# A change to a kernel

A Trainium2 kernel in raw Bass. Each change is traced through the code before it is run; then its result is given, and at the end why.

## The inputs

From the reference program:

~~~python
kernel_name = 'mk_conv_attn_hybrid_d2_conv_nhwc128_a3e8ec'
~~~

The reference program's inputs, by name, type and shape:

~~~text
x: float32 [8, 56, 56, 128]
L0_conv_w_in: float32 [128, 128]
L0_conv_b_in: float32 [128]
L0_conv_dw_w: float32 [128, 1, 3, 3]
L0_conv_dw_b: float32 [128]
L0_conv_bn_g: float32 [128]
L0_conv_bn_b: float32 [128]
L0_conv_bn_m: float32 [128]
L0_conv_bn_v: float32 [128]
L0_conv_w_off: float32 [128, 72]
L0_conv_b_off: float32 [72]
L0_conv_w_msk: float32 [128, 36]
L0_conv_b_msk: float32 [36]
L0_conv_w_out: float32 [128, 128]
L0_conv_b_out: float32 [128]
L0_conv_ln1_g: float32 [128]
L0_conv_ln1_b: float32 [128]
L0_conv_w_fc1: float32 [128, 512]
L0_conv_b_fc1: float32 [512]
L0_conv_w_fc2: float32 [512, 128]
L0_conv_b_fc2: float32 [128]
L0_conv_ln2_g: float32 [128]
L0_conv_ln2_b: float32 [128]
L0_conv_gamma1: float32 [128]
L0_conv_gamma2: float32 [128]
L1_attn_Wq: float32 [128, 128]
L1_attn_Wk: float32 [128, 128]
L1_attn_Wv: float32 [128, 128]
L1_ffn_router_w: float32 [128, 8]
L1_ffn_router_b: float32 [8]
L1_ffn_expert_w: float32 [8, 128, 128]
L1_ffn_expert_b: float32 [8, 128]
~~~

## The kernel

This version passes the check below. Parts that the changes do not touch are left out, as marked.

~~~python
from contextlib import ExitStack
import concourse.bass as bass
from concourse import mybir
F32 = mybir.dt.float32
I32 = mybir.dt.int32
U32 = mybir.dt.uint32
ALU = mybir.AluOpType
ACT = mybir.ActivationFunctionType
AX = mybir.AxisListType
C = 128
IMG = 56
PAD = IMG + 2
TOK = IMG * IMG
ROWS = 8
CH = ROWS * IMG
NJ = IMG // ROWS
TT = 112
NT = CH // TT
G = 4
# ... lines 20 to 24 left out
BLK = 7
SLOTS2 = 7
TABLES = 3
LEAD = 8
FIRST = 1
PRIMED = 16
RING = 4
HID = 4 * C
NH = HID // C
NE = 8
NEG = -1.0e30
PT_BANKS = (6, 3)
EXPERT_BANKS = ((4, 5), (6, 1))
MAGIC = 1597463007.0
class Steps:
    def __init__(self, eng, sem):
        self.eng, self.sem, self.n = eng, sem, 0
    def did(self, ins):
        ins.then_inc(self.sem, 1)
        self.n += 1
        return ins
    def wait(self):
        self.eng.wait_ge(self.sem, self.n)
    def restart(self):
        self.wait()
        self.eng.sem_clear(self.sem)
        self.n = 0
def per_parity(j):
    return (NJ + 1) // 2 if j % 2 == 0 else NJ // 2
def build(nc, x, w, consts, out):
    N = x.shape[0]
    NTOK = N * TOK
    TILES = NTOK // 128
    SLOTS = TILES // BLK
    PAIR_TILES = 2 * TOK // 128
    PAIRS = N // 2
# ... lines 61 to 67 left out
    def sb(name, shape, dt=F32):
        return ctx.enter_context(nc.sbuf_tensor(name, shape, dt))
    def sem(name):
        return ctx.enter_context(nc.semaphore(name))
    with ctx:
        bank = [ctx.enter_context(nc.psum_tensor(f"bank{i}", [128, 512], F32)) for i in range(8)]
        ident = sb("ident", [128, 128])
# ... lines 75 to 101 left out
        lower = sb("lower", [TT, NE * NE])
# ... lines 103 to 107 left out
        idx_s = sb("idx_s", [TT, 2, NT * GP], U32)
        wts_s = sb("wts_s", [TT, 2, NT * GP * CORNERS])
# ... lines 110 to 116 stand in the diff
        st = sb("st", [128, BLK, 6])
        mv = sb("mv", [128, BLK, 2])
        nwt = sb("nwt", [128, 6, BLK])
        seed = sb("seed", [128, BLK], I32)
# ... lines 121 to 131 left out
        t1 = sb("t1", [TT, NT, C])
# ... lines 133 to 136 left out
        gate = sb("gate", [TT, NT, NE])
# ... lines 138 to 140 left out
        arena = sb("arena", [128, NJ * CH])
        S = arena[0:TT, :].rearrange("p (c n) -> p c n", c=NJ)
        ng = NT * GP
        pos, above, low, frac, my = (
            arena[0:TT, 2 * ng * k:2 * ng * (k + 1)].rearrange("p (a e) -> p a e", a=2) for k in range(5))
        rnd = arena[0:TT, 10 * ng:12 * ng].bitcast(I32).rearrange("p (a e) -> p a e", a=2)
        spot = arena[0:TT, 12 * ng:13 * ng]
        msk = arena[0:TT, 13 * ng:14 * ng]
# ... lines 149 to 154 stand in the diff
        x_in = [sem(f"x_in{i}") for i in range(2)]
        table_out = [sem(f"table_out{i}") for i in range(2)]
# ... lines 157 to 161 left out
        gathered = [sem(f"gathered{i}") for i in range(RING)]
# ... lines 163 to 185 left out
        y_turned = sem("y_turned")
# ... lines 187 to 206 left out
        p_made = sem("p_made")
        p_turned = sem("p_turned")
        pT_kept = [sem(f"pT_kept{i}") for i in range(2)]
# ... lines 210 to 213 left out
        xmT_kept = sem("xmT_kept")
        route_made = sem("route_made")
        route_shifted = sem("route_shifted")
# ... lines 217 to 222 stand in the diff
        o_made = sem("o_made")
        dve_steps = sem("dve_steps")
        SC, SH, TMP = 0, 1, 2
        BG, BB, BM, BV, DB = 4, 5, 6, 7, 8
        table_v = table.rearrange("(n y x g) d -> n y x g d", n=TABLES, y=POS, x=POS, g=G)
# ... lines 228 to 241 left out
        def primed(eng, sems):
            for x_ in sems:
                eng.sem_inc(x_, FIRST)
# ... lines 245 to 252 left out
            return [0, 1] if j == 0 else [j + 1] if j + 1 < NJ else []
# ... lines 254 to 264 stand in the diff
                fixed = isinstance(p, int)
                for n in range(SLOTS2):
                    s = p * SLOTS2 + n
                    att = not (fixed and p == 0 and n == 0)
                    fronts = [2 * n + LEAD + h for h in range(2)]
# ... lines 270 to 302 stand in the diff
        def _(sp):
# ... lines 304 to 307 left out
            with nc.allow_non_contiguous_dma("constants"):
                const(ident[:, :], consts["ident"])
# ... lines 310 to 350 left out
            for n in range(1, TABLES):
                sp.dma_start(table_v[n].rearrange("y x g d -> x y (g d)"),
# ... lines 353 to 359 stand in the diff
                    for c in turned_in(j1):
                        sp.wait_ge(f_turned, FIRST + i1 * NJ + max(c - 1, 0))
                        sp.sem_inc(passed, 1)
# ... lines 363 to 365 left out
                for c in turned_in(j):
                    sp.wait_ge(f_proj_kept, FIRST + i * NJ + c + 1)
                    sp.sem_inc(passed, 1)
                    sp.dma_start(proj_d[c % 2].rearrange("(t p) c -> p t c", p=TT), proj[:, c % 2])\
                        .then_inc(proj_out[c % 2], 16)
                for c in turned_in(j):
                    sp.wait_ge(proj_out[c % 2], (i * per_parity(c) + c // 2) * 16 + 16)
                    sp.sem_inc(passed, 1)
# ... lines 374 to 380 left out
                sp.sem_inc(passed, 1)
# ... lines 382 to 385 left out
                if isinstance(i, int) and i == 0 and j == NJ - 1:
                    image_ready(0)
# ... lines 388 to 393 stand in the diff
                    sp.sem_inc(passed, 1)
                    sp.wait_ge(iw_out[par], PRIMED + (i + 1) * (32 * per_parity(par)))
                    sp.sem_inc(passed, 1)
            def ring_load(p, t):
                r = (p * PAIR_TILES + t) % RING
                sp.wait_ge(ring_free, p * PAIR_TILES + t + 1)
                sp.sem_inc(passed, 1)
                if not (isinstance(p, int) and p * PAIR_TILES + t == 0):
                    sp.wait_ge(iw_in, (p * PAIR_TILES + t) * 32)
                    sp.sem_inc(passed, 1)
                sp.dma_start(idx_r[:, bass.ds(r, 1)].rearrange("p o e -> p (o e)"), idx_t[p * PAIR_TILES + t])\
                    .then_inc(iw_in, 16)
                sp.dma_start(wts_r[:, bass.ds(r, 1)].rearrange("p o e -> p (o e)"), wts_t[p * PAIR_TILES + t])\
                    .then_inc(iw_in, 16)
            def tile(p, n, k):
                t = n * BLK + k + RING
                if isinstance(p, int) and p * PAIR_TILES + t >= TILES:
                    return
                if t == PAIR_TILES // 2:
                    image_ready(2 * p + 1)
# ... lines 414 to 420 stand in the diff
                if not last:
                    sp.dma_start(x1[:, :, :], x_slot[s + 1]).then_inc(xb_in, 16)
                sp.wait_ge(tok_out, PRIMED + s * 16 + 16)
                sp.sem_inc(passed, 1)
                for h in range(2):
                    if not (isinstance(s, int) and s == 0):
                        sp.wait_ge(t1_made, FIRST + s * (2 * NT) + NT * (h - 1))
                        sp.sem_inc(passed, 1)
                    sp.dma_start(tin[:, h], tok_pair[s, h]).then_inc(tok_in[h], 16)
            def experts(i, j, h, s):
                g = i * NJ + j
# ... lines 432 to 438 stand in the diff
            pool.memset(zeros, 0.0).then_inc(zeroed, 1)
            pool.dma_start(gidx[:, :], consts["gidx"]).then_inc(gathered[RING - 1], 16)
            with pool.Fori(0, TILES // RING) as q:
                for r in range(RING):
                    pool.wait_ge(iw_in, q * (RING * 32) + (r + 1) * 32)
                    pool.sem_inc(tile_begun, 1)
                    for e in range(GP):
                        pool.indirect_dma_start(
                            ring[:, r, e * CORNERS:(e + 1) * CORNERS, :].rearrange("p s c -> p (s c)"), None,
                            table, bass.IndirectOffsetOnAxis(ap=idx_r[:, r, e:e + 1], axis=0),
                        ).then_inc(gathered[r], 16)
                        if e == 5:
                            if r:
                                pool.wait_ge(gathered[r - 1], q * (16 * GP) + 16 * GP)
                            else:
                                pool.wait_ge(gathered[RING - 1], q * (16 * GP) + PRIMED)
                            pool.sem_inc(tile_ready, 1)
            pool.wait_ge(gathered[RING - 1], 16 * GP * (TILES // RING) + PRIMED)
            pool.sem_inc(tile_ready, 1)
# ... lines 458 to 466 stand in the diff
                    if c == 0:
                        act.wait_ge(f_convolved, FIRST + i * NJ)
                        act.wait_ge(f_flat, FIRST + i * NJ)
                    act.activation(xpad[:, 1 + ROWS * c:1 + ROWS * (c + 1), 1:1 + IMG],
                                   bank[0][:, 0:CH].rearrange("c (h w) -> c h w", w=IMG), ACT.Copy)\
                        .then_inc(f_padded, 1)
                act.wait_ge(f_convolved, FIRST + i * NJ + j + 1)
# ... lines 474 to 486 stand in the diff
                        .then_inc(x1T_kept, 1)
                for half, (k0, k1) in enumerate(((0, 4), (4, BLK))):
                    cols_ = (k1 - k0) * 128
                    act.wait_ge(fc2_made, FIRST + s * 2 + half)
                    for c in range(NH):
# ... lines 492 to 498 stand in the diff
                act.wait_ge(qkv_made, FIRST + g * 3 + 1)
                act.activation(qT[:, :], bank[1][:, 0:CH], ACT.Copy, scale=float(C) ** -0.5).then_inc(qkv_kept, 1)
                act.wait_ge(qkv_made, FIRST + g * 3 + 2)
                if j == 0:
                    act.wait_ge(pv_made, FIRST + units(i, 0, 0))
                act.activation(kT[:, j], bank[2][:, 0:CH], ACT.Copy).then_inc(qkv_kept, 1)
                act.wait_ge(qkv_made, FIRST + g * 3 + 3)
# ... lines 506 to 522 stand in the diff
                    if q >= 2:
                        act.wait_ge(t1_made, FIRST + qg - 1)
                    for c in range(j + 1):
                        act.activation(S[:, c], S[:, c], ACT.Exp, bias=nmax[:, 0:1],
                                       accum_out=rsum[:, q % 2, c:c + 1]).then_inc(p_made, 1)
                    for c in range(j + 1):
                        if c % 2 == 0:
                            act.wait_ge(p_turned, FIRST + u0 + c + 1)
                            act.wait_ge(pv_made, FIRST + u0 + max(c - 1, 0))
                            act.activation(pT[:, 0], bank[6][0:TT, 0:CH].rearrange("p (t k) -> p t k", t=NT),
# ... lines 533 to 538 stand in the diff
                act.activation(xnT[:, :], bank[0][:, 0:CH], ACT.Copy).then_inc(xmT_kept, 1)
                act.wait_ge(route_shifted, FIRST + g + 1)
# ... lines 541 to 547 stand in the diff
            primed(dve, (f_flat, f_proj_kept, f_logits_read, f_mask_shifted, f_iw_made, y_made, z_kept, x1_made,
                         m_kept, x2_made, xn_made, s_masked, max_made, pT_kept[1], t1_made, xm_made, route_shifted,
                         gate_made, experts_read, o_made))
            def rsqrt(val, n, p, eps, scratch):
                ve, half, y_, a_, b_ = (scratch[0:p, k, 0:n] for k in range(5))
                step.did(dve.tensor_scalar(ve, val, eps, None, ALU.add))
                step.wait()
                step.did(dve.tensor_scalar(half, ve, -0.5, None, ALU.mult))
                step.did(dve.tensor_scalar(seed[0:p, 0:n], ve.bitcast(I32), -0.5, MAGIC, ALU.mult, ALU.add))
# ... lines 557 to 588 left out
            step.did(dve.scalar_tensor_tensor(cols[:, SH:SH + 1], cols[:, TMP:TMP + 1], cols[:, SC:SC + 1],
                                              cols[:, BB:BB + 1], ALU.mult, ALU.add))
            for k in range(P9):
                step.did(dve.tensor_scalar(diag[:, k, :], ident[:, :], dw[:, k:k + 1], None, ALU.mult))
            step.did(dve.tensor_tensor(ln_a[:, :, :], ln_a[:, :, :], gamma[:, :, :], ALU.mult))
            step.did(dve.tensor_tensor(ln_c[:, :, :], ln_c[:, :, :], gamma[:, :, :], ALU.mult))
            for a in range(2):
                step.did(dve.tensor_tensor(grid[:, a], grid[:, a],
                                           b_om[:, a * GP:(a + 1) * GP].unsqueeze(1).broadcast_to([TT, NT, GP]),
                                           ALU.add))
# ... lines 599 to 605 stand in the diff
                    dve.wait_ge(f_projected, FIRST + i * NJ + max(c - 1, 0))
                    dve.tensor_copy(xflat[:, c % 2].rearrange("c (h w) -> c h w", w=IMG),
                                    xpad[:, 1 + ROWS * c:1 + ROWS * (c + 1), 1:1 + IMG]).then_inc(f_flat, 1)
                for c in turned_in(j):
                    dve.wait_ge(f_projected, FIRST + i * NJ + c + 1)
                    if not (isinstance(i, int) and i == 0 and c < 2):
                        dve.wait_ge(table_out[c % 2], (i * per_parity(c) + c // 2) * STORES)
# ... lines 613 to 618 stand in the diff
                for a in range(2):
                    step.did(dve.tensor_tensor(pos[:, a].rearrange("p (t e) -> p t e", t=NT),
                                               lt[:, :, a * GP:(a + 1) * GP], grid[:, a], ALU.add))
                dve.tensor_tensor(msk.rearrange("p (t e) -> p t e", t=NT), lt[:, :, 2 * GP:3 * GP],
                                  b_om[:, 2 * GP:].unsqueeze(1).broadcast_to([TT, NT, GP]), ALU.add)\
# ... lines 624 to 661 left out
                for dy in range(2):
                    step.did(dve.tensor_tensor(corner[:, dy, 1], my[:, dy], frac[:, 0], ALU.mult))
# ... lines 664 to 666 left out
                step.restart()
                dve.sem_inc(f_iw_made, 1)
# ... lines 669 to 694 stand in the diff
                    step.wait()
                    step.did(dve.tensor_tensor(z[:, :, :], z[:, :, :],
                                               ln_c[:, k_].unsqueeze(1).broadcast_to([128, BLK, C]), ALU.add))
                    step.wait()
                keep_z(s * BLK + BLK - 1, BLK - 1)
                dve.wait_ge(z_kept, FIRST + s * BLK + BLK)
                step.did(layer_norm(z, z, BLK, 128, 1e-5))
                step.wait()
                affine(0)
# ... lines 704 to 709 stand in the diff
                                      bank[4 + half][:, 0:(k1 - k0) * C].rearrange("p (k c) -> p k c", c=C),
                                      b_fc2[:, :].unsqueeze(1).broadcast_to([128, k1 - k0, C]), ALU.add)\
                        .then_inc(m_kept, 1)
                dve.wait_ge(m_kept, FIRST + s * 2 + 2)
                step.did(layer_norm(z, z, BLK, 128, 1e-5))
                step.wait()
                affine(1)
# ... lines 717 to 730 stand in the diff
                        dve.wait_ge(s_copied, FIRST + units_below(i, j, q) + c + 1)
                    else:
                        dve.wait_ge(s_made, FIRST + u0 + j + 1)
                        dve.wait_ge(p_turned, FIRST + u0)
                        dve.tensor_tensor(S[:, j], bank[4 + j % 2][0:TT, 0:CH],
                                          causal[:, (NT - 1 - q) * TT:(NT - 1 - q) * TT + CH], ALU.add)\
                            .then_inc(s_masked, 1)
                        dve.wait_ge(s_masked, FIRST + g * NT + q + 1)
                    step.did(dve.tensor_reduce(cmax[:, c:c + 1], S[:, c], AX.X, ALU.max))
                def row_max(q):
                    step.wait()
                    dve.wait_ge(p_made, FIRST + units(i, j, q))
# ... lines 743 to 753 stand in the diff
                            dve.wait_ge(p_turned, FIRST + u0 + c + 1)
                            dve.wait_ge(pv_made, FIRST + u0 + c - 1)
                            dve.tensor_copy(pT[:, 1], bank[3][0:TT, 0:CH].rearrange("p (t k) -> p t k", t=NT))\
                                .then_inc(pT_kept[1], 1)
                        if q + 1 < NT:
                            chunk_max(q + 1, c)
                    if q + 1 < NT:
                        row_max(q + 1)
                    dve.wait_ge(p_made, FIRST + u0 + j + 1)
                    step.did(dve.tensor_reduce(rinv[:, 0:1], rsum[:, q % 2, 0:j + 1], AX.X, ALU.add))
                    step.wait()
                    step.did(dve.reciprocal(rinv[:, 1:2], rinv[:, 0:1]))
                    step.wait()
# ... lines 767 to 772 stand in the diff
                dve.wait_ge(t1_made, FIRST + g * NT + NT)
                dve.wait_ge(xn_turned, FIRST + g + 1)
                layer_norm(t1, xn, NT, TT, 1e-5).then_inc(xm_made, 1)
                dve.wait_ge(route_made, FIRST + g + 1)
                step.did(dve.tensor_tensor(
                    lg[:, :, :], bank[2][0:TT, 0:NT * NE].rearrange("p (t e) -> p t e", e=NE),
                    b_rt[:, :].unsqueeze(1).broadcast_to([TT, NT, NE]), ALU.add))
# ... lines 780 to 785 left out
                dve.wait_ge(route_exp, FIRST + g + 1)
# ... lines 787 to 801 left out
                step.did(dve.scalar_tensor_tensor(
                    gate[:, :, :].rearrange("p t e -> p (t e)"), rank[:, :], 2.0,
                    lg[:, :, :].rearrange("p t e -> p (t e)"), ALU.is_lt, ALU.mult))
                step.wait()
                step.did(dve.tensor_reduce(sred[:, 1], gate[:, :, :], AX.X, ALU.add))
# ... lines 807 to 809 left out
                dve.tensor_tensor(gate[:, :, :], gate[:, :, :],
# ... lines 811 to 836 stand in the diff
                if isinstance(p, int) and 2 * NJ * p + f > N * NJ:
                    p, f = PAIRS, 0
                pe.wait_ge(f_proj_kept, FIRST + turned(p, f))
# ... lines 840 to 846 stand in the diff
                    pe.wait_ge(x_in[c % 2], (i * per_parity(c) + c // 2) * 16 + 16)
                    pe.wait_ge(f_padded, FIRST + i * NJ + c)
                    for t in range(NT):
                        ins = pe.transpose(bank[0][:, t * TT:(t + 1) * TT], xin[:, c % 2, t, :], ident[0:TT, 0:TT])
                    ins.then_inc(f_turned, 1)
                for c in turned_in(j):
                    turn(c)
                for c in turned_in(j):
                    pe.wait_ge(f_flat, FIRST + i * NJ + c + 1)
                    pe.wait_ge(f_proj_kept, FIRST + i * NJ + c)
                    for t in range(NT):
                        ins = pe.matmul(bank[1][0:TT, t * C:(t + 1) * C], xflat[:, c % 2, t * TT:(t + 1) * TT],
                                        w_in[:, :], start=True, stop=True)
                    ins.then_inc(f_projected, 1)
                for k in range(P9):
                    dy, dx = k // 3, k % 3
                    ins = pe.matmul(bank[2 + j % 2][:, 0:CH], diag[:, k, :],
                                    xpad[:, ROWS * j + dy:ROWS * j + dy + ROWS, dx:dx + IMG],
                                    start=(k == 0), stop=(k == P9 - 1))
                ins.then_inc(f_convolved, 1)
                pe.wait_ge(f_hidden, FIRST + i * NJ + j + 1)
                for t in range(NT):
# ... lines 869 to 882 stand in the diff
                for half, (k0, k1) in enumerate(halves):
                    for k in range(k0, k1):
                        ins = pe.transpose(bank[half][:, (k - k0) * 128:(k - k0 + 1) * 128], x1[:, k, :], ident[:, :])
                    ins.then_inc(x1_turned, 1)
                for half, (k0, k1) in enumerate(halves):
                    pe.wait_ge(x1T_kept, FIRST + s * 2 + half + 1)
                    for c in range(NH):
                        pe.wait_ge(hid_kept, FIRST + s * (2 * NH) + max(half * NH + c - 1, 0))
                        pe.matmul(bank[2 + c % 2][:, 0:(k1 - k0) * 128], w_fc1[:, c * C:(c + 1) * C],
                                  x1T[:, k0 * 128:k1 * 128], start=True, stop=True).then_inc(fc1_made, 1)
                    pe.wait_ge(hid_kept, FIRST + s * (2 * NH) + (half + 1) * NH)
                    for k in range(k0, k1):
                        for c in range(NH):
                            ins = pe.matmul(bank[4 + half][:, (k - k0) * C:(k - k0 + 1) * C],
# ... lines 897 to 903 stand in the diff
                for t in range(NT):
                    ins = pe.transpose(bank[0][:, t * TT:(t + 1) * TT], xn[:, t, :], ident[0:TT, 0:TT])
                ins.then_inc(xn_turned, 1)
                pe.wait_ge(xnT_kept, FIRST + g + 1)
                pe.matmul(bank[1][:, 0:CH], wq[:, :], xnT[:, :], start=True, stop=True).then_inc(qkv_made, 1)
                pe.matmul(bank[2][:, 0:CH], wk[:, :], xnT[:, :], start=True, stop=True).then_inc(qkv_made, 1)
                for t in range(NT):
# ... lines 911 to 918 stand in the diff
                    if c < 2:
                        pe.wait_ge(s_masked, FIRST + g * NT + q)
                    if j:
                        pe.wait_ge(s_copied, FIRST + units_below(i, j, q) + max(c - 1, 0))
                    pe.matmul(bank[4 + c % 2][0:TT, 0:CH], qT[:, q * TT:(q + 1) * TT], kT[:, c],
                              start=True, stop=True).then_inc(s_made, 1)
                def turn(q, c):
                    pe.wait_ge(p_made, FIRST + units(i, j, q) + c + 1)
                    pe.wait_ge(pT_kept[c % 2], FIRST + units_of(c % 2, i, j, q) + c // 2)
                    for t in range(NT):
# ... lines 929 to 938 stand in the diff
                            turn(q, c + 1)
                        if q + 1 < NT:
                            scores(q + 1, c)
                        pe.wait_ge(pT_kept[c % 2], FIRST + units_of(c % 2, i, j, q) + c // 2 + 1)
                        if c == 0:
                            pe.wait_ge(t1_made, FIRST + g * NT + q)
                        for t in range(NT):
# ... lines 946 to 951 stand in the diff
                for t in range(NT):
                    ins = pe.transpose(bank[0][:, t * TT:(t + 1) * TT], xn[:, t, :], ident[0:TT, 0:TT])
                ins.then_inc(xm_turned, 1)
                pe.wait_ge(xmT_kept, FIRST + g + 1)
                for t in range(NT):
                    ins = pe.matmul(bank[2][0:TT, t * NE:(t + 1) * NE], xnT[:, t * TT:(t + 1) * TT], w_rt[:, :],
                                    start=True, stop=True)
                ins.then_inc(route_made, 1)
                def expert(t):
                    for hf in range(2):
# ... lines 962 to 967 stand in the diff
                ins.then_inc(gate_turned, 1)
                pe.wait_ge(gT_kept, FIRST + g + 1)
# ... lines 970 to 979 stand in the diff
_NAMES.update({"L1_attn_" + n: n for n in ("Wq", "Wk", "Wv")})
# ... lines 981 to 1010 left out
~~~

## The check

Each version is built for the chip and then run in the instruction-level simulator with its race detector on. The run must end, and the outputs must be finite and agree with the reference within bounds. A version can fail by a data race, a semaphore race, a deadlock, NaN or inf, wrong values, a read of memory that it has not written, or a refusal by the build. The simulator fills memory that was never written with NaN and refuses most reads of bytes that still belong to an earlier tile.

## Change 1, to the kernel above

~~~diff
--- before.py
+++ after.py
@@ -110,7 +110,7 @@
         ring = sb("ring", [128, RING, GP * CORNERS, CG])
         idx_r = sb("idx_r", [128, RING, GP], U32)
         wts_r = sb("wts_r", [128, RING, GP * CORNERS])
-        y = sb("y", [128, C])
+        y = sb("y", [128, 2, C])
         yT = sb("yT", [128, 128])
         z = sb("z", [128, BLK, C])
         x1 = sb("x1", [128, BLK, C])
@@ -149,6 +149,7 @@
         mred = arena[0:TT, 14 * ng:14 * ng + 3 * NT * G].rearrange("p (a e) -> p a e", a=3)
         hid = arena[:, 0:NH * 512].rearrange("p (m n) -> p m n", m=NH)
         x1T = arena[:, NH * 512:NH * 512 + BLK * 128]
+        picked = arena[0:TT, 0:2 * (NE + 1) * C].rearrange("p (b e c) -> p b e c", b=2, c=C)
         zeros = ring[0:POS, RING - 1].rearrange("p e c -> p (e c)")[:, 0:G * CORNERS * CG]
         cst_in = sem("cst_in")
         border_out = sem("border_out")
@@ -217,6 +218,8 @@
         route_exp = sem("route_exp")
         gate_made = sem("gate_made")
         gate_turned = sem("gate_turned")
+        bias_made = sem("bias_made")
+        picked_made = sem("picked_made")
         gT_kept = sem("gT_kept")
         experts_made = sem("experts_made")
         experts_read = sem("experts_read")
@@ -254,11 +257,8 @@
         def turned(p, f):
             i, j = 2 * p + f // NJ, f % NJ
             return i * NJ + (min(j + 1, NJ) if j else 0)
-        def timeline(eng, tile, head, queries, experts, front, mlp):
-            def nothing(*_):
-                pass
-            tile, head, queries, experts, front, mlp = (
-                f or nothing for f in (tile, head, queries, experts, front, mlp))
+        def timeline(eng, tile, attention, experts, front, mlp):
+            attention = attention or (lambda i, j, h, s, fronts, first, second: None)
             def attended(p, a):
                 return 2 * p + a // NJ, a % NJ
             def slots(p):
@@ -270,33 +270,30 @@
                     live = [not (fixed and f + 2 * NJ * p >= N * NJ) for f in fronts]
                     for h in range(2):
                         i, j = attended(p, 2 * (n - 1) + h)
-                        tile(p, n, 3 * h)
+                        first, second, third = ((p, n, 3 * h + k) for k in (1, 2, 3))
                         if att:
-                            head(i, j, h, s, (p, fronts[h]))
-                            queries(i, j, h, 0)
-                        tile(p, n, 3 * h + 1)
-                        if att:
-                            queries(i, j, h, 1)
-                        tile(p, n, 3 * h + 2)
-                        if att:
+                            attention(i, j, h, s, (p, fronts[h]), first, second)
                             experts(i, j, h, s)
+                        else:
+                            tile(*first)
+                            tile(*second)
                         if live[h]:
-                            front(p, fronts[h], s, i * NJ + j + 1 if att else 0)
-                        if h == 1:
-                            tile(p, n, 6)
-                    mlp(s, n, fixed and p == PAIRS - 1 and n == SLOTS2 - 1, (p, fronts[1] + 1),
-                        i * NJ + j + 1 if att else 0)
+                            front(p, fronts[h], s, i * NJ + j + 1 if att else 0, third)
+                        else:
+                            tile(*third)
+                    last = fixed and p == PAIRS - 1 and n == SLOTS2 - 1
+                    mlp(s, n, last, (p, fronts[1] + 1), i * NJ + j + 1 if att else 0,
+                        None if last else (p, n, BLK))
             for f in range(LEAD):
                 front(0, f, 0, 0)
+            tile(0, 0, 0)
             slots(0)
             with eng.Fori(1, PAIRS - 1) as p:
                 slots(p)
             slots(PAIRS - 1)
             for h in range(2):
                 i, j = attended(PAIRS, h - 2)
-                head(i, j, h, SLOTS, (PAIRS, 0))
-                queries(i, j, h, 0)
-                queries(i, j, h, 1)
+                attention(i, j, h, SLOTS, (PAIRS, 0), None, None)
                 experts(i, j, h, SLOTS)
         block = ctx.enter_context(nc.Block())
         @block.sync
@@ -353,7 +350,7 @@
                              zeros.unsqueeze(1).broadcast_to([POS, POS, G * CORNERS * CG]))\
                     .then_inc(table_zeroed, 16)
             sp.wait_ge(border_out, 16 * 4)
-            def front(p, f, s, n_att):
+            def front(p, f, s, n_att, between=None):
                 i, j = 2 * p + f // NJ, f % NJ
                 i1, j1 = 2 * p + (f + 1) // NJ, (f + 1) % NJ
                 if not (isinstance(i1, int) and i1 >= N):
@@ -388,6 +385,8 @@
                     for r in range(RING):
                         ring_load(0, r)
                     sp.dma_start(x1[:, :, :], x_slot[0]).then_inc(xb_in, 16)
+                if between:
+                    tile(*between)
             def image_ready(i):
                 for par in range(2):
                     sp.wait_ge(table_out[par], (i + 1) * (STORES * per_parity(par)))
@@ -414,7 +413,13 @@
                 if t == PAIR_TILES:
                     image_ready(2 * p + 2)
                 ring_load(p, t)
-            def mlp(s, n, last, fronts, n_att):
+            def attention(i, j, h, s, fronts, first, second):
+                if first:
+                    tile(*first)
+                    tile(*second)
+            def mlp(s, n, last, fronts, n_att, between):
+                if between:
+                    tile(*between)
                 sp.wait_ge(x2_made, FIRST + s + 1)
                 sp.sem_inc(passed, 1)
                 sp.dma_start(tok_slot[s], z[:, :, :]).then_inc(tok_out, 16)
@@ -432,7 +437,7 @@
                 sp.wait_ge(o_made, FIRST + g + 1)
                 sp.sem_inc(passed, 1)
                 sp.dma_start(out_ch[i, j], o[:, :, :]).then_inc(o_out, 16)
-            timeline(sp, tile, None, None, experts, front, mlp)
+            timeline(sp, tile, attention, experts, front, mlp)
             sp.wait_ge(o_out, PRIMED + 16 * N * NJ)
         @block.gpsimd
         def _(pool):
@@ -458,9 +463,9 @@
         @block.scalar
         def _(act):
             primed(act, (f_padded, f_hidden, f_mask_exp, yT_kept, x1T_kept, hid_kept, xnT_kept, qkv_kept, s_copied,
-                         p_made, pT_kept[0], xmT_kept, route_exp, gT_kept))
+                         p_made, pT_kept[0], xmT_kept, route_exp, gT_kept, picked_made))
             act.wait_ge(pad_zeroed, 1)
-            def front(p, f, s, n_att):
+            def front(p, f, s, n_att, between=None):
                 i, j = 2 * p + f // NJ, f % NJ
                 for c in turned_in(j):
                     act.wait_ge(f_turned, FIRST + i * NJ + c + 1)
@@ -474,13 +479,18 @@
                 act.wait_ge(f_logits, FIRST + i * NJ + max(j - 1, 0))
                 act.activation(hT[:, j % 2], bank[2 + j % 2][:, 0:CH], ACT.Gelu,
                                bias=cols[:, SH:SH + 1], scale=cols[:, SC:SC + 1]).then_inc(f_hidden, 1)
+                if between:
+                    tile(*between)
                 act.wait_ge(f_mask_shifted, FIRST + i * NJ + j + 1)
                 act.activation(msk, msk, ACT.Exp).then_inc(f_mask_exp, 1)
             def tile(p, n, k):
-                t = p * PAIR_TILES + n * BLK + k
+                if k % BLK:
+                    turned_tile(p * PAIR_TILES + n * BLK + k - 1)
+            def turned_tile(t):
                 act.wait_ge(y_turned, FIRST + t + 1)
                 act.activation(yT[:, :], bank[7][:, 0:128], ACT.Copy).then_inc(yT_kept, 1)
-            def mlp(s, n, last, fronts, n_att):
+            def mlp(s, n, last, fronts, n_att, between):
+                turned_tile(s * BLK + BLK - 1)
                 for half, (k0, k1) in enumerate(((0, 4), (4, BLK))):
                     act.wait_ge(x1_turned, FIRST + s * 2 + half + 1)
                     act.activation(x1T[:, k0 * 128:k1 * 128], bank[half][:, 0:(k1 - k0) * 128], ACT.Copy)\
@@ -492,7 +502,7 @@
                         act.wait_ge(fc1_made, FIRST + s * (2 * NH) + half * NH + c + 1)
                         act.activation(hid[:, c, 0:cols_], bank[2 + c % 2][:, 0:cols_], ACT.Gelu,
                                        bias=b_fc1[:, c:c + 1]).then_inc(hid_kept, 1)
-            def head(i, j, h, s, fronts):
+            def attention(i, j, h, s, fronts, first, second):
                 g = i * NJ + j
                 act.wait_ge(xn_turned, FIRST + g + 1)
                 act.activation(xnT[:, :], bank[0][:, 0:CH], ACT.Copy).then_inc(xnT_kept, 1)
@@ -506,17 +516,16 @@
                 act.activation(v[:, NT * j:NT * (j + 1), :],
                                bank[3][0:TT, :].rearrange("p (t c) -> p t c", t=NT), ACT.Copy)\
                     .then_inc(qkv_kept, 1)
-            def queries(i, j, h, half):
-                g = i * NJ + j
                 def keep_scores(q, c):
                     u0 = units(i, j, q)
                     act.wait_ge(s_made, FIRST + u0 + c + 1)
                     act.wait_ge(p_turned, FIRST + (units(i, j, q - 1) + c + 1 if q else u0))
                     act.activation(S[:, c], bank[4 + c % 2][0:TT, 0:CH], ACT.Copy).then_inc(s_copied, 1)
-                if half == 0:
-                    for c in range(j):
-                        keep_scores(0, c)
-                for q in (2 * half, 2 * half + 1):
+                for c in range(j):
+                    keep_scores(0, c)
+                if first:
+                    tile(*first)
+                for q in range(NT):
                     u0, e0, qg = units(i, j, q), units_of(0, i, j, q), g * NT + q
                     act.wait_ge(max_made, FIRST + qg + 1)
                     act.wait_ge(s_copied, FIRST + units_below(i, j, q) + j)
@@ -533,6 +542,8 @@
                                            ACT.Copy).then_inc(pT_kept[0], 1)
                         if q + 1 < NT and c < j:
                             keep_scores(q + 1, c)
+                    if q == 1 and second:
+                        tile(*second)
             def experts(i, j, h, s):
                 g = i * NJ + j
                 act.wait_ge(xm_turned, FIRST + g + 1)
@@ -541,7 +552,15 @@
                 act.activation(lg[:, :, :], lg[:, :, :], ACT.Exp).then_inc(route_exp, 1)
                 act.wait_ge(gate_turned, FIRST + g + 1)
                 act.activation(gT[:, :], bank[0][0:NE, 0:CH], ACT.Copy).then_inc(gT_kept, 1)
-            timeline(act, tile, head, queries, experts, front, mlp)
+                for t in range(NT):
+                    act.wait_ge(experts_made, FIRST + g * NT + t + 1)
+                    act.wait_ge(experts_read, FIRST + g * NT + max(t - 1, 0))
+                    for e in range(NE):
+                        ins = act.activation(
+                            picked[:, t % 2, e], bank[EXPERT_BANKS[t % 2][e // 4]][0:TT, (e % 4) * C:(e % 4 + 1) * C],
+                            ACT.Copy, scale=gate[:, t, e:e + 1])
+                    ins.then_inc(picked_made, 1)
+            timeline(act, tile, attention, experts, front, mlp)
         @block.vector
         def _(dve):
             step = Steps(dve, dve_steps)
@@ -599,7 +618,7 @@
             step.restart()
             dve.sem_inc(ring_free, RING)
             dve.sem_inc(consts_made, 1)
-            def front(p, f, s, n_att):
+            def front(p, f, s, n_att, between=None):
                 i, j = 2 * p + f // NJ, f % NJ
                 for c in turned_in(j):
                     dve.wait_ge(f_padded, FIRST + i * NJ + c + 1)
@@ -613,6 +632,8 @@
                     dve.tensor_tensor(proj[:, c % 2], bank[1][0:TT, :].rearrange("p (t c) -> p t c", t=NT),
                                       b_in[:, :].unsqueeze(1).broadcast_to([TT, NT, C]), ALU.add)\
                         .then_inc(f_proj_kept, 1)
+                if between:
+                    tile(*between)
                 lt = bank[4][0:TT, :].rearrange("p (t e) -> p t e", t=NT)
                 by_group = msk.rearrange("p (g e) -> p g e", e=P9)
                 dve.wait_ge(f_logits, FIRST + i * NJ + j + 1)
@@ -669,26 +690,31 @@
             def keep_z(t, k):
                 dve.wait_ge(z_made, FIRST + t + 1)
                 dve.tensor_tensor(z[:, k, :], bank[7][:, 128:128 + C], b_out[:, :], ALU.add).then_inc(z_kept, 1)
-            def tile(p, n, k):
+            def multiply(p, n, k):
                 t = p * PAIR_TILES + n * BLK + k
-                if k:
-                    keep_z(t - 1, k - 1)
                 r = t % RING
                 dve.wait_ge(tile_ready, t + 2)
-                dve.wait_ge(y_turned, FIRST + t)
+                dve.wait_ge(y_turned, FIRST + t - (1 if k % BLK else 0))
                 corners = ring[:, bass.ds(r, 1)].rearrange("p o e c -> p (o e) c")
                 step.did(dve.tensor_tensor(
                     corners, corners,
                     wts_r[:, bass.ds(r, 1)].rearrange("p o e -> p (o e)").unsqueeze(2)
                     .broadcast_to([128, GP * CORNERS, CG]), ALU.mult))
+            def sum_up(p, n, k):
+                t = p * PAIR_TILES + n * BLK + k
                 step.restart()
                 dve.tensor_reduce(
-                    y[:, :].rearrange("p (g c) -> p g c", g=G),
-                    ring[:, bass.ds(r, 1)].rearrange("p o (g e) c -> p (o g) c e", g=G), AX.X, ALU.add)\
+                    y[:, k % BLK % 2].rearrange("p (g c) -> p g c", g=G),
+                    ring[:, bass.ds(t % RING, 1)].rearrange("p o (g e) c -> p (o g) c e", g=G), AX.X, ALU.add)\
                     .then_inc(y_made, 1)
+                if k % BLK:
+                    keep_z(t - 1, k - 1)
                 dve.wait_ge(y_made, FIRST + t + 1)
                 dve.sem_inc(ring_free, 1)
-            def mlp(s, n, last, fronts, n_att):
+            def tile(p, n, k):
+                multiply(p, n, k)
+                sum_up(p, n, k)
+            def mlp(s, n, last, fronts, n_att, between):
                 def affine(k_):
                     step.did(dve.tensor_tensor(z[:, :, :], z[:, :, :],
                                                ln_a[:, k_].unsqueeze(1).broadcast_to([128, BLK, C]), ALU.mult))
@@ -704,6 +730,8 @@
                 dve.wait_ge(xb_in, s * 16 + 16)
                 dve.tensor_tensor(x1[:, :, :], z[:, :, :], x1[:, :, :], ALU.add).then_inc(x1_made, 1)
                 dve.wait_ge(x1_made, FIRST + s + 1)
+                if between:
+                    tile(*between)
                 for half, (k0, k1) in enumerate(((0, 4), (4, BLK))):
                     dve.wait_ge(fc2_made, FIRST + s * 2 + half + 1)
                     dve.tensor_tensor(z[:, k0:k1, :],
@@ -717,14 +745,13 @@
                 dve.tensor_tensor(z[:, :, :], z[:, :, :], x1[:, :, :], ALU.add).then_inc(x2_made, 1)
                 step.restart()
                 dve.wait_ge(tok_out, PRIMED + s * 16 + 16)
-            def head(i, j, h, s, fronts):
+            def attention(i, j, h, s, fronts, first, second):
                 g = i * NJ + j
                 dve.wait_ge(tok_in[h], s * 16)
                 dve.wait_ge(xm_turned, FIRST + g)
                 layer_norm(tin[:, h], xn, NT, TT, 1e-5).then_inc(xn_made, 1)
-                step.restart()
-            def queries(i, j, h, half):
-                g = i * NJ + j
+                if first:
+                    tile(*first)
                 def chunk_max(q, c):
                     u0 = units(i, j, q)
                     if c < j:
@@ -743,11 +770,10 @@
                     dve.tensor_reduce(nmax[:, 0:1], cmax[:, 0:j + 1], AX.X, ALU.max, negate=True)\
                         .then_inc(max_made, 1)
                     dve.wait_ge(max_made, FIRST + g * NT + q + 1)
-                if half == 0:
-                    for c in range(j + 1):
-                        chunk_max(0, c)
-                    row_max(0)
-                for q in (2 * half, 2 * half + 1):
+                for c in range(j + 1):
+                    chunk_max(0, c)
+                row_max(0)
+                for q in range(NT):
                     u0 = units(i, j, q)
                     for c in range(j + 1):
                         if c % 2:
@@ -767,6 +793,10 @@
                     dve.wait_ge(pv_made, FIRST + u0 + j + 1)
                     dve.scalar_tensor_tensor(t1[:, q, :], bank[1][0:TT, 0:C], rinv[:, 1:2], tin[:, h, q, :],
                                              ALU.mult, ALU.add).then_inc(t1_made, 1)
+                    if second and q == 0:
+                        multiply(*second)
+                    if second and q == 1:
+                        sum_up(*second)
                 step.restart()
             def experts(i, j, h, s):
                 g = i * NJ + j
@@ -811,26 +841,23 @@
                                   sred[:, 2].unsqueeze(2).broadcast_to([TT, NT, NE]), ALU.mult)\
                     .then_inc(gate_made, 1)
                 dve.wait_ge(o_out, PRIMED + g * 16)
-                dve.wait_ge(gate_made, FIRST + g + 1)
+                dve.wait_ge(bias_made, FIRST + g + 1)
                 for t in range(NT):
-                    dve.wait_ge(experts_made, FIRST + g * NT + t + 1)
-                    ot = o[:, t, :]
-                    step.did(dve.tensor_tensor(ot, bank[3][0:TT, t * C:(t + 1) * C], t1[:, t, :], ALU.add))
-                    for e in range(NE):
-                        step.wait()
-                        step.did(dve.scalar_tensor_tensor(
-                            ot, bank[EXPERT_BANKS[t % 2][e // 4]][0:TT, (e % 4) * C:(e % 4 + 1) * C],
-                            gate[:, t, e:e + 1], ot, ALU.mult, ALU.add))
+                    step.did(dve.tensor_tensor(picked[:, t % 2, NE], bank[3][0:TT, t * C:(t + 1) * C],
+                                               t1[:, t, :], ALU.add))
                     step.wait()
-                    dve.sem_inc(experts_read, 1)
+                    dve.wait_ge(picked_made, FIRST + g * NT + t + 1)
+                    dve.tensor_reduce(o[:, t, :], picked[:, t % 2].rearrange("p e c -> p c e"), AX.X, ALU.add)\
+                        .then_inc(experts_read, 1)
+                dve.wait_ge(experts_read, FIRST + g * NT + NT)
                 dve.sem_inc(o_made, 1)
                 step.restart()
-            timeline(dve, tile, head, queries, experts, front, mlp)
+            timeline(dve, tile, attention, experts, front, mlp)
         @block.tensor
         def _(pe):
             primed(pe, (f_turned, f_projected, f_convolved, f_logits, y_turned, z_made, x1_turned, fc1_made,
                         fc2_made, xn_turned, qkv_made, s_made, p_turned, pv_made, xm_turned, route_made,
-                        gate_turned, experts_made))
+                        gate_turned, bias_made, experts_made))
             pe.wait_ge(consts_made, 1)
             def banks_left(fronts, n_mlp, n_att):
                 p, f = fronts
@@ -840,7 +867,7 @@
                 pe.wait_ge(f_logits_read, FIRST + p * (2 * NJ) + f)
                 pe.wait_ge(m_kept, FIRST + n_mlp * 2)
                 pe.wait_ge(experts_read, FIRST + n_att * NT)
-            def front(p, f, s, n_att):
+            def front(p, f, s, n_att, between=None):
                 i, j = 2 * p + f // NJ, f % NJ
                 banks_left((p, f), s, n_att)
                 def turn(c):
@@ -869,14 +896,19 @@
                     ins = pe.matmul(bank[4][0:TT, t * C:t * C + 3 * GP], hT[:, j % 2, t * TT:(t + 1) * TT],
                                     w_om[:, :], start=True, stop=True)
                 ins.then_inc(f_logits, 1)
+                if between:
+                    tile(*between)
             def tile(p, n, k):
-                t = p * PAIR_TILES + n * BLK + k
+                if k % BLK:
+                    project(p * PAIR_TILES + n * BLK + k - 1, k - 1)
+            def project(t, k):
                 pe.wait_ge(y_made, FIRST + t + 1)
                 pe.wait_ge(z_kept, FIRST + t)
-                pe.transpose(bank[7][:, 0:128], y[:, :], ident[:, :]).then_inc(y_turned, 1)
+                pe.transpose(bank[7][:, 0:128], y[:, k % 2], ident[:, :]).then_inc(y_turned, 1)
                 pe.wait_ge(yT_kept, FIRST + t + 1)
                 pe.matmul(bank[7][:, 128:128 + C], yT[:, :], w_out[:, :], start=True, stop=True).then_inc(z_made, 1)
-            def mlp(s, n, last, fronts, n_att):
+            def mlp(s, n, last, fronts, n_att, between):
+                project(s * BLK + BLK - 1, BLK - 1)
                 banks_left(fronts, s, n_att)
                 pe.wait_ge(x1_made, FIRST + s + 1)
                 halves = ((0, 4), (4, BLK))
@@ -897,7 +929,7 @@
                                             hid[:, c, (k - k0) * 128:(k - k0 + 1) * 128], w_fc2[:, c, :],
                                             start=(c == 0), stop=(c == NH - 1))
                     ins.then_inc(fc2_made, 1)
-            def head(i, j, h, s, fronts):
+            def attention(i, j, h, s, fronts, first, second):
                 g = i * NJ + j
                 banks_left(fronts, s, g)
                 pe.wait_ge(xn_made, FIRST + g + 1)
@@ -911,8 +943,6 @@
                     ins = pe.matmul(bank[3][0:TT, t * C:(t + 1) * C], xnT[:, t * TT:(t + 1) * TT], wv[:, :],
                                     start=True, stop=True)
                 ins.then_inc(qkv_made, 1)
-            def queries(i, j, h, half):
-                g = i * NJ + j
                 def scores(q, c):
                     if q == 0 and c in (0, j):
                         pe.wait_ge(qkv_kept, FIRST + g * 3 + (3 if c == j else 1))
@@ -929,10 +959,11 @@
                         ins = pe.transpose(bank[PT_BANKS[c % 2]][0:TT, t * TT:(t + 1) * TT],
                                            S[:, c, t * TT:(t + 1) * TT], ident[0:TT, 0:TT])
                     ins.then_inc(p_turned, 1)
-                if half == 0:
-                    for c in range(j + 1):
-                        scores(0, c)
-                for q in (2 * half, 2 * half + 1):
+                for c in range(j + 1):
+                    scores(0, c)
+                if first:
+                    tile(*first)
+                for q in range(NT):
                     turn(q, 0)
                     for c in range(j + 1):
                         if c < j:
@@ -946,6 +977,8 @@
                             ins = pe.matmul(bank[1][0:TT, 0:C], pT[:, c % 2, t], v[:, NT * c + t],
                                             start=(c == 0 and t == 0), stop=(c == j and t == NT - 1))
                         ins.then_inc(pv_made, 1)
+                    if q == 1 and second:
+                        tile(*second)
             def experts(i, j, h, s):
                 g = i * NJ + j
                 pe.wait_ge(xm_made, FIRST + g + 1)
@@ -962,6 +995,8 @@
                         ins = pe.matmul(bank[EXPERT_BANKS[t % 2][hf]][0:TT, :], xnT[:, t * TT:(t + 1) * TT],
                                         w_ex[:, 4 * hf:4 * hf + 4, :], start=True, stop=True)
                     ins.then_inc(experts_made, 1)
+                expert(0)
+                expert(1)
                 pe.wait_ge(gate_made, FIRST + g + 1)
                 for t in range(NT):
                     ins = pe.transpose(bank[0][0:NE, t * TT:(t + 1) * TT], gate[:, t, :], ident[0:TT, 0:TT])
@@ -970,10 +1005,11 @@
                 for t in range(NT):
                     ins = pe.matmul(bank[3][0:TT, t * C:(t + 1) * C], gT[:, t * TT:(t + 1) * TT], b_ex[:, :],
                                     start=True, stop=True)
-                for t in range(NT):
-                    pe.wait_ge(experts_read, FIRST + g * NT + max(t - 1, 0))
+                ins.then_inc(bias_made, 1)
+                for t in range(2, NT):
+                    pe.wait_ge(picked_made, FIRST + g * NT + t - 1)
                     expert(t)
-            timeline(pe, tile, head, queries, experts, front, mlp)
+            timeline(pe, tile, attention, experts, front, mlp)
 _CONV = ["w_in", "b_in", "dw_w", "dw_b", "bn_g", "bn_b", "bn_m", "bn_v", "w_off", "b_off", "w_msk", "b_msk",
          "w_out", "b_out", "ln1_g", "ln1_b", "w_fc1", "b_fc1", "w_fc2", "b_fc2", "ln2_g", "ln2_b", "gamma1", "gamma2"]
 _NAMES = {"L0_conv_" + n: n for n in _CONV}
~~~

### Trace

1. Hunks in order.
- `y` becomes `[128, 2, C]`.
- `picked` is a new view of `arena[0:TT, 0:2304]`.
- New semaphores are `bias_made` and `picked_made`.
- `timeline`: `head` and `queries` merge into `attention`. Tiles are called inside attention, front (`between`) and mlp. Tile 0 moves ahead of `slots`, and the call with k = BLK goes into mlp.
- SP: `tile` calls move, and `attention` appears.
- ACT: `picked_made` is primed, tiles lag by one, `turned_tile` appears, and eight scaled copies per t go into `picked`.
- DVE: `tile` splits into `multiply` and `sum_up`, y is indexed `k % BLK % 2`, keep_z moves after the reduce, and experts use `picked`.
- PE: `project` lags by one, `expert(0)` and `expert(1)` are hoisted, and `bias_made` follows the bias matmuls.

2. Tile numbering. PAIR_TILES = 2·3136/128 = 49, with 7 slots of 7. Calls are `tile(0,0,0)`, then k = 1..6 per slot, then k = 7 in mlp. Slot 0 gives tiles 0..7 and slot 1 gives 8..14. Slot 6 of a pair gives 43..49, and 49 is the next pair's tile 0. The last mlp passes None, so each tile occurs once and the last is TILES-1. The branches `if att: ... else` and `if live[h] ... else` each call every tile once.

3. Do the two halves of y match? DVE writes `y[:, k % BLK % 2]`: k = 0..6 gives 0,1,0,1,0,1,0, and k = 7 gives 0. PE at tile k runs `project(t-1, k-1)` on `y[:, (k-1) % 2]`, and mlp projects index 6 from half 0. These match. Tiles 6 and 7 share half 0. For k = 7, `dve.wait_ge(y_turned, FIRST + t - (1 if k % BLK else 0))` asks for FIRST+7, so tile 6 has been transposed. For k = 2 it asks for FIRST+1, so tile 0 has. For t = 8 (k = 1) it asks for FIRST+7, while half 1 was last used by tile 5. The overwrite is covered in each case.

4. Bank 7 and z. `project(t)` waits `z_kept >= FIRST + t`, meaning tile t-1 has been copied out. It transposes, waits for yT_kept, then multiplies. ACT's read of columns 0:128 lies between the two PE writes, and DVE's read of 128:256 precedes the next transpose. yT is rewritten only after y_turned of t, which follows the matmul of t-1; the Trainium skill's TensorE page says MATMULs complete in program order. Tile 7 skips keep_z, since mlp has already done `keep_z(s * BLK + BLK - 1, BLK - 1)`. z[:,0] is next written at k = 1 of the next slot, after the closing `dve.wait_ge(tok_out, ...)`. So z is not touched during the MLP.

5. Can the lagged tile deadlock? DVE at tile 1 does multiply, reduce, then waits for z_made of tile 0. PE reaches `project(0)` needing y_made of tile 0, already given, and ACT's `turned_tile(0)` needs only that transpose. In attention, PE puts `first` after all `scores(0, c)`. Those need qkv_kept, s_copied from ACT's `keep_scores(0, c)`, which precede ACT's `first`, and s_masked of the earlier query. None needs the DVE work after `first`.

For `second`, DVE multiplies after q = 0, where y_turned of t-2 came at PE's `first`. It sums after q = 1, and its z_made comes after PE's q = 1 loop. That loop needs t1_made of q = 0, pT_kept and s_masked for q = 1, all earlier on DVE. No cycle results.

6. Front and mlp. DVE runs `third` before reading logits; PE's tile comes after f_logits and ACT's after f_hidden, neither needing the delayed DVE part. SP's `third` ends its front. Call k loads tile k+4 and waits `ring_free >= t+1`, i.e. DVE finished tile k. DVE's tile k needs tile_ready k+2, thus tile k+1 loaded, which was SP's call k-3. In mlp, SP waits for DVE tile 7, which precedes DVE's fc2 wait and needs only xb_in from an earlier load and PE's opening `project`.

7. Image gates. `t == PAIR_TILES // 2` = 24 is reached at call 20: slot 2, k = 6, within front 13, which is row 6 of image 2p+1. SP calls it after that front's printed body. `t == 49` is call 45: slot 6, k = 3, front 20, which is row 6 of image 2p+2. For p = PAIRS-1 the TILES return comes first. DVE needs tile 24 loaded only at call 23 and tile 49 only at call 48. The lines that store the index rows are partly left out; the gates keep their position after the front.

8. Steps counter. The removed restart after `layer_norm` leaves a count running into `first`, where `sum_up` restarts after waiting for all of it. In the tail `first` is None, and attention's closing restart handles it. Every Fori pass begins and ends at zero, because mlp ends with `step.restart()`.

9. `picked` against arena. The shape is 2·9·128 = 2304 of 3136 columns, e = 9. S is its previous content. PE's S transposes precede experts_made and bias_made. DVE's maxima precede gate_made, hence gate_turned, which ACT awaits. So both writers follow all readers of S. Afterwards DVE's front writes `pos` after its `experts_read >= FIRST + g*NT + NT`. The next S needs s_made, behind `banks_left(fronts, s, g)` on experts_read. ACT's x1T and hid follow x1_made, later on DVE.

10. Inside experts. ACT at t = 2 waits `experts_read >= FIRST + 4g + 1`, so slot 0 has been reduced; t = 3 waits for +2. Does DVE's own write at t = 2 overtake its reduce of t = 0? Between them stands `step.wait()` on the add of t = 1, later in the strict FIFO queue. The reduce waits for the step and for picked_made t+1. That count comes from the last of eight ACT copies, and the Trainium skill's PSUM page gives ScalarE a strict FIFO queue with updates at completion. `gate` reaches ACT through gate_turned.

11. Expert banks. `expert(0)` writes 4,5 and `expert(1)` writes 6,1 before gate_made. Earlier readers were score copies (awaited through p_made and s_masked before t1), pT in bank 6 (pT_kept), and PV in bank 1, where DVE waits t1_made before xm_made. PE awaits xm_made. t = 2 waits `picked_made >= FIRST+4g+1`, so banks 4,5 are free; t = 3 waits for +2, freeing 6,1. Bank 3's bias follows pT_kept[1], and DVE reads it after bias_made. ACT on 4,5 overlaps only PE work in 0 and 3, so no bank collision arises.

12. Order among PE, ACT and DVE in experts: expert 0 and 1, gate transpose, gT_kept, bias, then expert 2 awaiting picked 1. ACT copies t = 0 after gT_kept, and t = 2 awaits read 1, which needs bias_made and picked 1. It runs through.

13. Values and legality. The sum is Σ gate·expert + bias + t1 as before, reordered in fp32. ACT reads PSUM with a `[TT,1]` scale and writes SBUF. The reduce runs on the free axis. `o` is guarded by o_out, and o_made follows experts_read. SBUF grows by 512 bytes per partition.

14. Weighing. No open fault stands. The riskiest new access is ACT writing `picked` over S in the arena; `act.wait_ge(gate_turned, FIRST + g + 1)` with experts_made closes it, and `experts_read` closes reuse. The remaining doubt lies in left-out lines. The forecast is a pass.

Verdict before the run: it passes the check (chance of passing: 88 in 100).

### Result

The version passed the check.

## Why change 1 passed

A near version deadlocked:

~~~text
DeadlockException: Deadlock detected!
simulate(): machine quiescent with 15 timeline(s) still parked — deadlock:
  Core 0: ACT waits for DVE, DVE waits for PE, PE waits for ACT.
  The program has branches, so an instruction said to be still to come may never run.
  Core 0: ACT is stuck at I-4714 (Activation, kernel.py:483): f_mask_shifted (Sem134) is 9 and must be >= 10. DVE I-13525 (TensorTensor, kernel.py:651) would add 1, but comes 8 instructions after I-13513, where DVE is stuck; 33 more instructions would add to it.
  Core 0: DVE is stuck at I-13513 (TensorTensor, kernel.py:692): z_made (Sem143) is 3 and must be >= 4. PE I-31184 (Matmult, kernel.py:909) would add 1, but PE is
~~~

From that version to this one:

~~~diff
--- before.py
+++ after.py
@@ -480,8 +480,8 @@
                 act.activation(hT[:, j % 2], bank[2 + j % 2][:, 0:CH], ACT.Gelu,
                                bias=cols[:, SH:SH + 1], scale=cols[:, SC:SC + 1]).then_inc(f_hidden, 1)
+                if between:
+                    tile(*between)
                 act.wait_ge(f_mask_shifted, FIRST + i * NJ + j + 1)
                 act.activation(msk, msk, ACT.Exp).then_inc(f_mask_exp, 1)
-                if between:
-                    tile(*between)
             def tile(p, n, k):
                 if k % BLK:
@@ -543,5 +543,5 @@
                         if q + 1 < NT and c < j:
                             keep_scores(q + 1, c)
-                    if q == 2 and second:
+                    if q == 1 and second:
                         tile(*second)
             def experts(i, j, h, s):
@@ -978,5 +978,5 @@
                                             start=(c == 0 and t == 0), stop=(c == j and t == NT - 1))
                         ins.then_inc(pv_made, 1)
-                    if q == 2 and second:
+                    if q == 1 and second:
                         tile(*second)
             def experts(i, j, h, s):
~~~

The place most easily broken is the tile that each engine runs inside `front`. DVE runs it before reading the logits. There `sum_up` calls `keep_z(t - 1, k - 1)`, which waits for `z_made`. PE's `project` gives that only after `yT_kept`, and ACT gives `yT_kept` in `turned_tile`. Only after this tile does DVE reach the TensorTensor that adds to `f_mask_shifted`. ACT must therefore run `tile(*between)` before `act.wait_ge(f_mask_shifted, FIRST + i * NJ + j + 1)`. The passing version does so, right after the Gelu.

The near version put ACT's tile after the mask Exp, and its message closes the circle. ACT stands at `f_mask_shifted` 9, needing 10: front 8, the first front inside a slot, since `LEAD = 8`. DVE stands at `z_made` 3, needing 4: `keep_z` of tile 2, called from tile 3, which is that front's tile. The message says that PE waits for ACT; its text breaks off before naming PE's wait, likely `yT_kept` of tile 2.

The rule comes from the code and the message: each engine takes its own waits in order, so a wait placed ahead of the work that its setter needs closes a cycle. On a chip the same waits would hang; that was not run.

The trace in hindsight. The forecast was right. Step 6 decided it, though it never quotes the `f_mask_shifted` wait, and step 14 ranks `picked` as riskier.

Step 11, "ACT on 4,5 overlaps only PE work in 0 and 3", is false: at t = 2 ACT reads banks 4 and 5 while `expert(3)`, released by `picked_made` at FIRST + 4g + 2, may write 6 and 1. The banks are still disjoint.

Step 5, "all earlier on DVE", is false for `pT_kept[0]`, which ACT increments.

Step 4, "z is not touched during the MLP", is false: `mlp` itself rewrites z; only tile 7 skips `keep_z`.

Step 6, "needs only xb_in from an earlier load" and PE's `project`, is false: DVE's tile 7 also waits for `tile_ready`, and that `project` needs `yT_kept` from the `turned_tile` that opens ACT's `mlp`. Neither closes a cycle.

Step 7 rested partly on left-out store lines. The pass settles that doubt for the simulator.

To carry over. When interleaved work is moved within several engines' streams, check on each engine that its part stands before any wait whose setter comes after the same work on another engine, where that work needs this engine's part, directly or through others.
